# Octonion gated feed-forward with ternary weights, attention bound test, slow fallback

A Trainium2 kernel in raw Bass, and a series of changes to it. Each change is traced through the code, then its result is given.

The kernel walks one list, `units`, on several engines at once: the tensor engine fills bank pair `n % 4` of `acc` for unit n, and the scalar and vector engines finish units n, n - 1 and n - 2. T and S units turn the staged weights into ternary slots of `wg`, `wu` and `wd`; X, G, U and N units carry each group of 256 rows through transform, gate, up and down products. GpSimd computes the inverse deviations and the sums and residues of the hidden values of every U unit but the last, while the SP queue loads `x`, `w_up`, `w_down` and the tables and stores the result. F and R units form a bound whose flag decides whether the rows take a slow path at the end. Counting semaphores, one per kind of step, order all accesses across and within engines.

## The inputs

The reference program's inputs, by name, type and shape:

~~~text
L0_attn_x: float32 [1, 2048, 1024]
L0_ffn_w_gate: float32 [8, 341, 128]
L0_ffn_w_up: float32 [8, 341, 128]
L0_ffn_w_down: float32 [8, 128, 341]
~~~

## The kernel

This version passes the check below. Parts that the changes do not touch are left out, as marked.

~~~python
def octonion_ffn_attention_kernel(nc, x, w_gate, w_up, w_down, dft, lag, out):
    import concourse.bass as bass
    from concourse import mybir
    from contextlib import ExitStack
    F32, F16, I32 = mybir.dt.float32, mybir.dt.float16, mybir.dt.int32
    ALU, ACT, AX = mybir.AluOpType, mybir.ActivationFunctionType, mybir.AxisListType
    P = 128
    ROWS, D = x.shape
    NJ, HB, DB = w_gate.shape
    NC = 3
    CH = -(-HB // NC)
    WIDE = tuple(len(range(c, HB, NC)) for c in range(NC))
    T = 256
    NT = T // P
    G = ROWS // T
    NTILE = ROWS // P
    N_W = NJ * HB * DB
    EPS = 1e-5
    XS = 512.0
    HS = 2.0 ** -7
    POWER = 1.0 / 4096.0
    MARGIN = 112.0
    LAG_SCALE = 16.0
    NL = lag.shape[2]
    NQ = dft.shape[1]
    TOP = 6
    STEPS = 35
    UP_SPECTRAL = (((0, 0, 10), (0, 11, 12), (1, 1, 13), (1, 10, 11), (2, 4, 8), (2, 15, 14), (3, 5, 15), (3, 14, 9)),
                   ((0, 6, 12), (0, 7, 8), (1, 12, 13), (1, 13, 9), (2, 2, 14), (2, 3, 10), (3, 8, 15), (3, 9, 11)))
    UP_TERMS = (((0, 18, 1), (0, 19, 5), (1, 20, 3), (1, 23, 6), (2, 16, 2), (2, 21, 4), (3, 17, 7), (3, 22, 0)),
                ((0, 19, 1), (0, 20, 6), (1, 18, 4), (1, 23, 2), (2, 21, 0), (2, 22, 5), (3, 16, 7), (3, 17, 3)))
    DOWN_SPECTRAL = (((0, 2, 9), (0, 9, 13), (1, 3, 12), (1, 8, 8), (2, 6, 11), (2, 13, 15), (3, 7, 14), (3, 12, 10)),
                     ((0, 0, 15), (0, 11, 8), (1, 1, 9), (1, 10, 14), (2, 4, 13), (2, 15, 10), (3, 5, 11), (3, 14, 12)))
    DOWN_TERMS = (((0, 20, 2), (0, 23, 7), (1, 16, 1), (1, 17, 5), (2, 18, 3), (2, 21, 4), (3, 19, 6), (3, 22, 0)),
                  ((0, 21, 2), (0, 24, 4), (1, 19, 0), (1, 20, 7), (2, 22, 5), (2, 23, 1), (3, 18, 6), (3, 25, 3)))
    UP_EIGHTS = ((16, 0, 1, 1), (17, 1, 3, -1), (20, 4, 2, 1), (22, 6, 2, -1))
    DOWN_EIGHTS = ((16, 0, 4, 1), (20, 4, 2, -1), (22, 6, 2, 1), (24, 0, 2, -1))
    NS, NSD = 24, 26
# ... lines 39 to 55 left out
    N = len(units)
    place = {u: n for n, u in enumerate(units)}
    def rank(kinds):
        return {u: i for i, u in enumerate(u for u in units if u[0] in kinds)}
# ... lines 60 to 63 left out
    LAST = len(u_no) - 1
    halves, free_after = {}, {}
    spare = [(i, None) for i in range(8)]
    for u in units:
# ... lines 68 to 71 left out
            free_after[u[1:3]] = [n for _, n in two if n]
        if u[0] == "N":
            spare += [(halves[u[1], c][u[2]], u) for c in range(NC)]
    sum_at, var_at, rstd_at, norm_at, dot_at = {}, {}, {}, {}, {}
    for g in range(2, G):
        a, b = g - 2, g - 1
        sum_at[place["U", a, 2, 0]], sum_at[place["G", a, 2, 1]] = (g, 0), (g, 1)
        var_at[place["U", a, 2, 1]], var_at[place["F", b]] = (g, 0), (g, 1)
        rstd_at[u_no["U", a, 2, 1]] = g
        norm_at[place["G", b, 0, 1]], norm_at[place["U", b, 0, 1]] = (g, 0), (g, 1)
        dot_at[place["N", b - 1, 0]], dot_at[place["X", g, 0]] = (g, 0), (g, 1)
    dot_at[place["T", 1, 0]], dot_at[place["S", 1]] = (0, 0), (0, 1)
    sum_at[place["G", 0, 0, 0]], sum_at[place["G", 0, 0, 1]] = (1, 0), (1, 1)
    var_at[place["U", 0, 0, 0]], var_at[place["U", 0, 0, 1]] = (1, 0), (1, 1)
    rstd_at[1] = 1
    norm_at[place["U", 0, 1, 0]], norm_at[place["G", 0, 1, 1]] = (1, 0), (1, 1)
    dot_at[place["T", 0, 2]], dot_at[place["T", 1, 2]] = (1, 0), (1, 1)
    bound_at = place["N", G - 2, 1]
    ctx = ExitStack()
    with ctx:
        def sb(name, shape, dt):
            return ctx.enter_context(nc.sbuf_tensor(name, shape, dt))
        def sem(name):
            return ctx.enter_context(nc.semaphore(name))
        wg = sb("wg", [P, NC, NS, P], F16)
        wu = sb("wu", [P, NC, NS, P], F16)
        wd = sb("wd", [CH, NSD, NC, DB], F16)
        xop = sb("xop", [P, 2, 2 * NJ, 2, T], F16)
        hop = sb("hop", [P, 8, 2 * NJ, 2, P], F16)
        hx = sb("hx", [P, 4, 4, T], F32)
# ... lines 102 to 144 left out
        slow_xx = slow[:, 4 * D:6 * D]
        slow_acc = slow[:, 6 * D:7 * D]
        slow_junk = slow[:, 7 * D:8 * D]
        slow_mask = slow[:, 8 * D:9 * D]
        slow_top = slow[:, 9 * D:9 * D + 8]
        slow_neg = slow[:, 9 * D + 8:9 * D + 9]
        slow_st = slow[:, 9 * D + 16:9 * D + 32]
        acc = ctx.enter_context(nc.psum_tensor("acc", [P, 4, 2, 512], F32))
        def bank_pair(n, rows=P):
            return acc[0:rows, n % 4, :, :]
        x_in = [sem(f"x_in{t}") for t in range(NT)]; zx_in = [sem(f"zx_in{t}") for t in range(NT)]
        w_in = [sem(f"w_in{m}") for m in range(3)]; tab_in = sem("tab_in"); out_st = sem("out_st")
        const_done = sem("const_done"); pchain = sem("pchain"); zeroed = sem("zeroed"); row_zero = sem("row_zero"); padded = sem("padded")
        abs_done = [sem(f"abs_done{m}") for m in range(3)]
        total_mm = sem("total_mm"); total_read = sem("total_read"); thr_done = [sem(f"thr_done{m}") for m in range(3)]
        wt_mm = sem("wt_mm"); sign_done = sem("sign_done"); tern_done = sem("tern_done"); pairs_done = sem("pairs_done")
        slots_done = sem("slots_done"); eights_done = sem("eights_done"); scales_done = sem("scales_done")
        x_mm = sem("x_mm"); spec_mm = sem("spec_mm"); term_mm = sem("term_mm"); dft_mm = sem("dft_mm"); lag_mm = sem("lag_mm"); flag_mm = sem("flag_mm")
        copied = sem("copied"); l1_done = sem("l1_done"); y_done = sem("y_done")
        xhi_done = sem("xhi_done"); xhs_done = sem("xhs_done"); xlo_done = sem("xlo_done"); x_ready = sem("x_ready"); fold_done = sem("fold_done")
        silu_done = sem("silu_done"); h_done = sem("h_done"); hhi_done = sem("hhi_done"); h_free = sem("h_free")
        hpair_done = sem("hpair_done"); hs_done = sem("hs_done"); hhs_done = sem("hhs_done"); h_ready = sem("h_ready")
        sum_done = sem("sum_done"); mean_done = sem("mean_done"); var_done = sem("var_done");
        newton = sem("newton"); ln_done = sem("ln_done"); norm_done = sem("norm_done"); dot_done = sem("dot_done")
        power_done = sem("power_done"); bound_done = sem("bound_done"); z_done = sem("z_done"); tail_pair = sem("tail_pair"); tail_sum = sem("tail_sum"); tail_ready = sem("tail_ready"); out_done = sem("out_done")
        chain = sem("chain"); flag_sum = sem("flag_sum"); flag_done = sem("flag_done"); dve_tick = sem("dve_tick")
        s_sem = {n: sem("slow_" + n) for n in ("x_in", "ex_in", "dve", "act", "st", "ob")}
        s_lag = sem("slow_lag"); s_add = sem("slow_add")
        x_rows = x.rearrange("(n p) d -> n p d", p=P)
        out_rows = out.rearrange("(n p) d -> n p d", p=P)
        block = ctx.enter_context(nc.Block())
        def half_of(c_halves, first, level):
            a, b = c_halves
            return hop[0:CH, a:b + 1:b - a, first:first + 4, level, :]
        def by_tile(a):
            return a.rearrange("p i (b t) -> p b i t", t=P)
        @block.sync
        def _(sp):
            for t in range(NT):
                sp.dma_start(xr[:, t, :], x_rows[t, :, :]).then_inc(x_in[t], 16)
            for lo, hi in ((0, 96), (96, 112), (112, 113)):
                if lo == 96:
                    sp.wait_ge(row_zero, 2)
                sp.dma_start(stage[1][lo:hi, :].rearrange("p (j e) -> p j e", j=NJ),
                             w_up[:, NC * lo:NC * hi, :].rearrange("j (p c) d -> p j (c d)", c=NC)).then_inc(w_in[1], 16)
            sp.dma_start(stage[1][113:114, :].rearrange("p (j e) -> p j e", j=NJ)[:, :, 0:2 * DB],
                         w_up[:, NC * 113:HB, :].rearrange("j (p c) d -> p j (c d)", c=2)).then_inc(w_in[1], 16)
            sp.dma_start(down_stage, w_down.rearrange("j o h -> o j h")).then_inc(w_in[2], 16)
            sp.dma_start(dft_sb[:, :, :], dft).then_inc(tab_in, 16)
            sp.dma_start(lag_sb[:, :, :], lag).then_inc(tab_in, 16)
            def load_x(g):
                sp.wait_ge(x_mm, x_no["X", g - 1, 1] + 1)
                sp.wait_ge(dot_done, NT * g)
                for t in range(NT):
                    sp.dma_start(xr[:, t, :], x_rows[NT * g + t, :, :]).then_inc(x_in[t], 16)
            load_x(1)
            load_x(2)
            sp.wait_ge(slots_done, len(t_no))
            sp.wait_ge(eights_done, len(t_no))
            for t in range(NT):
                sp.dma_start(zx[:, t, :], x_rows[t, :, :]).then_inc(zx_in[t], 16)
            for g in range(G):
                for t in range(NT):
                    k = NT * g + t
                    sp.wait_ge(out_done, k + 1)
                    sp.dma_start(out_rows[k, :, :], zx[:, t, :]).then_inc(out_st, 16)
                    if g < G - 1:
                        sp.wait_ge(out_st, 16 * (k + 1))
                        sp.dma_start(zx[:, t, :], x_rows[k + NT, :, :]).then_inc(zx_in[t], 16)
                    if t == 0 and g + 3 < G:
                        load_x(g + 3)
            sp.wait_ge(out_st, 16 * NTILE)
            sp.nop()
        @block.tensor
        def _(pe):
            pe.wait_ge(const_done, 2)
            def bank_free(u):
                kind = u[0]
# ... lines 223 to 228 left out
                elif kind == "X":
                    pe.wait_ge(x_ready, x_no[u] + 1)
                elif kind == "F":
                    pe.wait_ge(bound_done, f_no[u] + 1)
# ... lines 233 to 273 left out
            for n in range(N + 2):
                if n < N:
# ... lines 276 to 279 left out
                    if kind in "GU":
# ... lines 281 to 283 left out
                        if u == ("G", 0, 0, 0):
                            pe.wait_ge(padded, 2)
                        if kind == "G" and u[2:] == (0, 0):
                            pe.wait_ge(x_ready, 2 * u[1] + 2)
# ... lines 288 to 301 left out
                    elif kind == "F":
                        if u[1] == 0:
                            pe.wait_ge(tab_in, 32)
                        pe.wait_ge(fold_done, u[1] + 1)
                        pe.wait_ge(xhs_done, x_no["X", u[1], 0] + 1)
                        for m in range(NQ):
                            for q in range(NQ):
# ... lines 309 to 312 left out
                    elif kind == "T":
                        _, m, c = u
                        if c == 0:
                            pe.wait_ge(w_in[m], 64 if m < 2 else 16)
                        for j in range(NJ):
                            if m < 2:
# ... lines 319 to 324 left out
                    elif kind == "S":
                        pe.wait_ge(abs_done[u[1]], 2 if u[1] == 0 else 1)
                        nc.tensor.matmul(acc[:, n % 4, 0, 0:2], ones[:, :], asum[:, u[1], :], start=True, stop=True).then_inc(total_mm, 1)
                    elif kind == "R":
                        pe.wait_ge(flag_sum, 1)
                        nc.tensor.matmul(acc[:, n % 4, 0, 0:1], ones[:, :], fs[:, :], start=True, stop=True).then_inc(flag_mm, 1)
                if n >= 2:
                    u = units[n - 2]
# ... lines 333 to 342 left out
                                last = nc.tensor.matmul(acc[:, (n - 2) % 4, 1, NL * t:NL * (t + 1)], pw[:, m, P * t:P * (t + 1)], lag_sb[:, m, :],
                                                        start=t == 0 and m == 0, stop=t == NT - 1 and m == NQ - 1)
                        last.then_inc(lag_mm, 1)
        @block.scalar
        def _(act):
            for lo, hi in ((0, 96), (96, 112), (112, 113)):
                if lo == 96:
                    act.wait_ge(row_zero, 1)
                act.dma_start(stage[0][lo:hi, :].rearrange("p (j e) -> p j e", j=NJ),
                              w_gate[:, NC * lo:NC * hi, :].rearrange("j (p c) d -> p j (c d)", c=NC)).then_inc(w_in[0], 16)
            act.dma_start(stage[0][113:114, :].rearrange("p (j e) -> p j e", j=NJ)[:, :, 0:2 * DB],
                          w_gate[:, NC * 113:HB, :].rearrange("j (p c) d -> p j (c d)", c=2)).then_inc(w_in[0], 16)
            def row_sum(g, t):
                k = NT * g + t
                act.wait_ge(x_in[t], 16 * (g + 1))
                if k:
                    act.wait_ge(sum_done, k)
                if g:
                    act.wait_ge(var_done, NT * g)
                nc.scalar.activation(junk[:, :], xr[:, t, :], ACT.Copy, accum_out=sm[:, k:k + 1]).then_inc(sum_done, 1)
                if t == NT - 1:
                    act.wait_ge(sum_done, k + 1)
                    nc.scalar.activation(nm[:, NT * g:NT * g + NT], sm[:, NT * g:NT * g + NT], ACT.Copy, scale=-1.0 / D).then_inc(mean_done, 1)
            def row_var(g, t):
                k = NT * g + t
                act.wait_ge(mean_done, g + 1)
                act.wait_ge(sum_done, NT * g + NT)
                if k:
                    act.wait_ge(var_done, k)
                nc.scalar.activation(junk[:, :], xr[:, t, :], ACT.Square, bias=nm[:, k:k + 1], accum_out=vr[:, k:k + 1]).then_inc(var_done, 1)
            def normalise(g, t):
                k = NT * g + t
                act.wait_ge(ln_done, g + 1)
                nc.scalar.activation(xr[:, t, :], xr[:, t, :], ACT.Identity, bias=nmrs[:, k:k + 1], scale=rs[:, k:k + 1]).then_inc(norm_done, 1)
            def absolute(m):
                act.wait_ge(w_in[m], 64 if m < 2 else 16)
                act.wait_ge(zeroed, 1)
                whole = NJ * NC * DB
                if m == 0:
                    nc.scalar.activation(abs_junk[0:CH, whole // 2:whole], stage[0][0:CH, whole // 2:whole], ACT.Abs, accum_out=asum[0:CH, 0, 1:2]).then_inc(abs_done[0], 1)
                elif m == 1:
                    act.wait_ge(abs_done[0], 2)
                    nc.scalar.activation(abs_junk[0:CH, 0:whole], stage[1][0:CH, :], ACT.Abs, accum_out=asum[0:CH, 1, 0:1]).then_inc(abs_done[1], 1)
                else:
                    act.wait_ge(abs_done[1], 1)
                    nc.scalar.activation(abs_junk[:, 0:NJ * HB], stage[2], ACT.Abs, accum_out=asum[:, 2, 0:1]).then_inc(abs_done[2], 1)
            def signs(n, u):
                _, m, c = u
                k = t_no[u]
                rows, cols = (P, WIDE[c]) if m < 2 else (WIDE[c], DB)
                act.wait_ge(wt_mm, k + 1)
                act.wait_ge(thr_done[m], 1)
                if k >= 2:
                    act.wait_ge(pairs_done, k - 1)
                    act.wait_ge(eights_done, k - 1)
                for b in range(2):
                    nc.scalar.activation(wt[k % 2][0:rows, 4 * b:4 * b + 4, 0:cols],
                                         acc[0:rows, n % 4, b, :].rearrange("p (j d) -> p j d", j=4)[:, :, 0:cols],
                                         ACT.Sign, bias=thr[0:rows, m:m + 1]).then_inc(sign_done, 1)
            def eights(u):
                _, m, c = u
                k = t_no[u]
                act.wait_ge(tern_done, 2 * k + 2)
                for slot, j, count, sign in UP_EIGHTS if m < 2 else DOWN_EIGHTS:
                    if m < 2:
                        dst = (wg, wu)[m][:, c, slot:slot + count, 0:WIDE[c]]
                        src = wt[k % 2][:, j:j + count, 0:WIDE[c]]
                    else:
                        dst = wd[0:WIDE[c], slot:slot + count, c, :]
                        src = wt[k % 2][0:WIDE[c], j:j + count, :]
                    last = nc.scalar.activation(dst, src, ACT.Copy, scale=8.0 * sign)
                last.then_inc(eights_done, 1)
            for n in range(N + 8):
# ... lines 416 to 434 left out
                if n < N:
# ... lines 436 to 444 left out
                    if kind in "GUNX":
# ... lines 446 to 449 left out
                        if kind == "X":
                            act.wait_ge(x_mm, x_no[u] + 1)
                            nc.scalar.activation(pk[:, q % 2, :, :], pair[:, :, T:2 * T], ACT.Copy, scale=XS).then_inc(copied, 1)
                            nc.scalar.activation(xop[:, u[1] % 2, 4 * u[2]:4 * u[2] + 4, 0, :], pair.rearrange("p b (i t) -> p (b i) t", t=T),
                                                 ACT.Copy, scale=XS).then_inc(xhi_done, 1)
                        else:
                            act.wait_ge(spec_mm, prod_no[u] + 1)
                            if kind == "N":
                                nc.scalar.activation(pk[:, q % 2, :, :].rearrange("p y (i t) -> p y i t", t=P),
                                                     pair.rearrange("p y (s t) -> p y s t", t=P)[:, :, 1::2, :], ACT.Copy).then_inc(copied, 1)
                            else:
                                nc.scalar.activation(pk[0:CH, q % 2, :, :], pair[0:CH, :, T:2 * T], ACT.Copy).then_inc(copied, 1)
                    if kind == "F":
                        act.wait_ge(dft_mm, f_no[u] + 1)
                        nc.scalar.activation(pw[:, :, :].rearrange("p m t -> p (m t)"), acc[:, n % 4, 0, :], ACT.Square, scale=POWER).then_inc(power_done, 1)
                    if u == ("T", 1, 0):
                        absolute(1)
                    if u == ("G", 0, 0, 1):
                        absolute(2)
                if 2 <= n < N + 2 and units[n - 2][0] == "G":
                    u = units[n - 2]
                    m = g_no[u]
                    pair = bank_pair(n - 2, CH)
                    act.wait_ge(term_mm, prod_no[u] + 1)
                    if m >= 4:
                        act.wait_ge(h_free, m - 3)
                    if m == 0:
                        act.wait_ge(scales_done, 1)
                        act.wait_ge(abs_done[2], 1)
                    four = pair.rearrange("p b (i t) -> p (b i) t", t=T)
                    if u[3] == 0:
                        nc.scalar.activation(hx[0:CH, m % 4, 0:3, :], four[:, 0:3, :], ACT.Silu, scale=gsc[0:CH, :])
                        nc.scalar.activation(hx[0:CH, m % 4, 3, :], four[:, 3, :], ACT.Silu, scale=ngsc[0:CH, :]).then_inc(silu_done, 1)
                    else:
                        nc.scalar.activation(hx[0:CH, m % 4, :, :], four, ACT.Silu, scale=gsc[0:CH, :]).then_inc(silu_done, 1)
                if 1 <= n <= N:
                    u = units[n - 1]
                    if u[0] == "X":
                        act.wait_ge(y_done, 4 * quad_no[u] + 4)
                        nc.scalar.activation(xop[:, u[1] % 2, NJ + 4 * u[2]:NJ + 4 * u[2] + 4, 0, :],
                                             bank_pair(n - 1).rearrange("p b (i t) -> p (b i) t", t=T), ACT.Copy).then_inc(xhs_done, 1)
                    if u[0] == "T":
                        signs(n - 1, u)
                        eights(u)
                    if u[0] == "N":
                        _, g, t = u
                        k = NT * g + t
                        act.wait_ge(zx_in[t], 16 * (g + 1))
                        nc.scalar.activation(zx[:, t, :], zx[:, t, :], ACT.Identity, bias=nmrs[:, k:k + 1], scale=onep[:, k:k + 1]).then_inc(z_done, 1)
                if n in sum_at:
                    row_sum(*sum_at[n])
                if n in var_at:
                    row_var(*var_at[n])
                if n in norm_at:
                    normalise(*norm_at[n])
            act.wait_ge(flag_done, 1)
            rows_left = act.value_load(flag[0:1, 0:1])
# ... lines 507 to 519 left out
        def _(dve):
            count = [0]
            def link(ins):
                count[0] += 1
                ins.then_inc(chain, 1)
                dve.wait_ge(chain, count[0])
            nc.vector.memset(asum[:, :, :], 0.0).then_inc(zeroed, 1)
            for wm in (wg, wu):
                nc.vector.memset(wm[:, :, :, WIDE[2]:P], 0.0).then_inc(padded, 1)
            dve.wait_ge(padded, 2)
            dve.wait_ge(zeroed, 1)
            def thresholds(n, m):
                dve.wait_ge(total_mm, m + 1)
                nc.vector.tensor_reduce(tot[:, m:m + 1], acc[:, n % 4, 0, 0:2], AX.X, ALU.add).then_inc(total_read, 1)
                dve.wait_ge(total_read, m + 1)
                nc.vector.tensor_scalar_mul(thr[:, m:m + 1], tot[:, m:m + 1], 0.5 / N_W).then_inc(thr_done[m], 1)
                dve.wait_ge(thr_done[m], 1)
            def up_scales():
                nc.vector.tensor_scalar_mul(gsc[:, :], thr[:, 0:1], 0.5 / XS)
                nc.vector.tensor_scalar_mul(ngsc[:, :], thr[:, 0:1], -0.5 / XS)
                link(nc.vector.reciprocal(hsc[:, :], thr[:, 0:1]))
                link(nc.vector.tensor_scalar_mul(nhsc[:, :], hsc[:, :], -HS / (8.0 * XS)))
                nc.vector.tensor_scalar_mul(hsc[:, :], hsc[:, :], HS / (8.0 * XS)).then_inc(scales_done, 1)
                dve.wait_ge(scales_done, 1)
            def out_scales():
                link(nc.vector.tensor_scalar(osc[:, :], thr[:, 0:1], thr[:, 1:2], 2.0 / HS, ALU.mult, ALU.mult))
                link(nc.vector.tensor_tensor(osc[:, :], osc[:, :], thr[:, 2:3], ALU.mult))
                link(nc.vector.tensor_scalar_mul(nosc[:, :], osc[:, :], -1.0))
            def weight_slots(n, u):
# ... lines 549 to 562 left out
                nc.vector.tensor_tensor(s[:, 0:3:2, :, :], two[:, :, 0, :, :], two[:, :, 1, :, :], ALU.add)
                nc.vector.tensor_tensor(s[:, 1:4:2, :, :], two[:, :, 0, :, :], two[:, :, 1, :, :], ALU.subtract).then_inc(pairs_done, 1)
                dve.wait_ge(pairs_done, k + 1)
                for op, (a, alu) in enumerate(((0, ALU.add), (0, ALU.subtract), (1, ALU.add), (1, ALU.subtract))):
# ... lines 567 to 572 left out
            def dot(g, t):
                k = NT * g + t
                dve.wait_ge(norm_done, NT * g + NT)
                if k:
                    dve.wait_ge(dot_done, k)
                nc.vector.scalar_tensor_tensor(dj[:, :], xr[:, t, 0:D // 2], 1.0, xr[:, t, D // 2:D], ALU.mult, ALU.mult,
                                               accum_out=dots[:, k:k + 1]).then_inc(dot_done, 1)
            def bound():
                dve.wait_ge(bound_done, G)
                dve.wait_ge(ln_done, G)
                dve.wait_ge(dot_done, NTILE)
                link(nc.vector.tensor_tensor(hb[:, :], rs[:, :], rs[:, :], ALU.mult))
                link(nc.vector.tensor_scalar(hb[:, :], hb[:, :], -LAG_SCALE * D * EPS, LAG_SCALE * D, ALU.mult, ALU.add))
                link(nc.vector.scalar_tensor_tensor(hb[:, :], dots[:, :], -2.0 * LAG_SCALE, hb[:, :], ALU.mult, ALU.add))
                link(nc.vector.tensor_tensor(hb[:, :], hb[:, :], dmin[:, :], ALU.min))
                link(nc.vector.tensor_scalar(hb[:, :], hb[:, :], MARGIN * LAG_SCALE, None, ALU.is_lt))
                nc.vector.tensor_reduce(fs[:, :], hb[:, :], AX.X, ALU.add).then_inc(flag_sum, 1)
            def quad_parts(n, u):
# ... lines 591 to 597 left out
                else:
                    four = [pair[:, i // 2, T * (i % 2):T * (i % 2 + 1)] for i in range(4)]
                    odd = [pk[0:rows, q % 2, i, :] for i in range(2)]
                    room = [bd[0:rows, q % 2, i, :] for i in range(2)]
                return four, odd, room
            def first_adds(n, u):
                kind, q = u[0], quad_no[u]
                (p0, p1, p2, _), (o1, o3), (b, d) = quad_parts(n, u)
                if kind == "X" and u[2] == 1:
                    b, d = d, b
                dve.wait_ge(copied, q + 1)
                if q >= 2:
                    dve.wait_ge(y_done, 4 * q - 4)
                if kind == "X":
                    nc.vector.scalar_tensor_tensor(b, p2, XS, o3, ALU.mult, ALU.add).then_inc(l1_done, 1)
                    dve.wait_ge(xlo_done, x_no[u] + 1)
                    nc.vector.scalar_tensor_tensor(p1, p0, XS, o1, ALU.mult, ALU.subtract).then_inc(l1_done, 1)
                    nc.vector.scalar_tensor_tensor(d, p2, XS, o3, ALU.mult, ALU.subtract).then_inc(l1_done, 1)
                    dve.wait_ge(l1_done, 4 * q + 2)
                    nc.vector.scalar_tensor_tensor(p0, p0, XS, o1, ALU.mult, ALU.add).then_inc(l1_done, 1)
                else:
                    nc.vector.tensor_tensor(b, p2, o3, ALU.add).then_inc(l1_done, 1)
                    nc.vector.tensor_tensor(p1, p0, o1, ALU.subtract).then_inc(l1_done, 1)
                    nc.vector.tensor_tensor(d, p2, o3, ALU.subtract).then_inc(l1_done, 1)
                    dve.wait_ge(l1_done, 4 * q + 2)
                    nc.vector.tensor_tensor(p0, p0, o1, ALU.add).then_inc(l1_done, 1)
            def second_adds(n, u):
                kind, q = u[0], quad_no[u]
                (p0, p1, p2, p3), _, (b, d) = quad_parts(n, u)
                dve.wait_ge(l1_done, 4 * q + 3)
                if kind == "X" and u[2] == 1:
                    if u[1] > 0:
                        dve.wait_ge(dft_mm, u[1])
                    nc.vector.tensor_tensor(fold1[:, :], p1, b, ALU.add).then_inc(fold_done, 1)
                if kind == "N":
                    nc.vector.tensor_tensor(p3, p1, d, ALU.subtract).then_inc(y_done, 1)
                    dve.wait_ge(l1_done, 4 * q + 4)
                    nc.vector.tensor_tensor(p2, p0, b, ALU.subtract).then_inc(y_done, 1)
                    dve.wait_ge(y_done, 4 * q + 1)
                    nc.vector.tensor_tensor(p1, p1, d, ALU.add).then_inc(y_done, 1)
                    dve.wait_ge(y_done, 4 * q + 2)
                    nc.vector.tensor_tensor(p0, p0, b, ALU.add).then_inc(y_done, 1)
                elif kind == "X":
                    nc.vector.scalar_tensor_tensor(p3, p1, -1.0, d, ALU.mult, ALU.add).then_inc(y_done, 1)
                    dve.wait_ge(l1_done, 4 * q + 4)
                    nc.vector.scalar_tensor_tensor(p2, p0, -1.0, b, ALU.mult, ALU.add).then_inc(y_done, 1)
                    dve.wait_ge(y_done, 4 * q + 1)
                    if u[2] == 1:
                        dve.wait_ge(fold_done, u[1] + 1)
                    nc.vector.tensor_tensor(p1, p1, d, ALU.add).then_inc(y_done, 1)
                    dve.wait_ge(y_done, 4 * q + 2)
                    nc.vector.tensor_tensor(p0, p0, b, ALU.add).then_inc(y_done, 1)
                elif u[3] == 0:
                    nc.vector.scalar_tensor_tensor(p3, p1, -1.0, d, ALU.mult, ALU.subtract).then_inc(y_done, 1)
                    dve.wait_ge(l1_done, 4 * q + 4)
                    nc.vector.scalar_tensor_tensor(p2, p0, -1.0, b, ALU.mult, ALU.subtract).then_inc(y_done, 1)
                    dve.wait_ge(y_done, 4 * q + 1)
                    nc.vector.scalar_tensor_tensor(p1, p1, -1.0, d, ALU.mult, ALU.add).then_inc(y_done, 1)
                    dve.wait_ge(y_done, 4 * q + 2)
                    nc.vector.scalar_tensor_tensor(p0, p0, -1.0, b, ALU.mult, ALU.add).then_inc(y_done, 1)
                else:
                    nc.vector.tensor_tensor(p3, p1, d, ALU.add).then_inc(y_done, 1)
                    dve.wait_ge(l1_done, 4 * q + 4)
                    nc.vector.tensor_tensor(p2, p0, b, ALU.add).then_inc(y_done, 1)
                    dve.wait_ge(y_done, 4 * q + 1)
                    nc.vector.tensor_tensor(p1, p1, d, ALU.subtract).then_inc(y_done, 1)
                    dve.wait_ge(y_done, 4 * q + 2)
                    nc.vector.tensor_tensor(p0, p0, b, ALU.subtract).then_inc(y_done, 1)
            def split_last(v):
                _, g, c, Y = v
# ... lines 668 to 672 left out
                nc.vector.tensor_tensor(four[:, 0:3:2, :], h[:, 0:4:2, :], h[:, 1:4:2, :], ALU.add)
                nc.vector.tensor_tensor(four[:, 1:4:2, :], h[:, 0:4:2, :], h[:, 1:4:2, :], ALU.subtract).then_inc(tail_pair, 1)
                dve.wait_ge(tail_pair, 1)
                nc.vector.tensor_tensor(sums[:, 0:2, :], four[:, 0:2, :], four[:, 2:4, :], ALU.add)
                nc.vector.tensor_tensor(sums[:, 2:4, :], four[:, 0:2, :], four[:, 2:4, :], ALU.subtract).then_inc(tail_sum, 1)
                dve.wait_ge(hhi_done, LAST + 1)
                nc.vector.tensor_tensor(half_of(halves[g, c], 4 * Y, 1), by_tile(h), half_of(halves[g, c], 4 * Y, 0), ALU.subtract)
                dve.wait_ge(hhs_done, LAST + 1)
                dve.wait_ge(tail_sum, 1)
                nc.vector.tensor_tensor(half_of(halves[g, c], NJ + 4 * Y, 1), by_tile(sums), half_of(halves[g, c], NJ + 4 * Y, 0), ALU.subtract).then_inc(tail_ready, 1)
                dve.wait_ge(tail_ready, 1)
            for n in range(N + 2):
                u = units[n] if n < N else ("",)
                kind = u[0]
                if kind == "X":
                    four = bank_pair(n).rearrange("p b (i t) -> p (b i) t", t=T)
                    at = 4 * u[2]
                    dve.wait_ge(xhi_done, x_no[u] + 1)
                    nc.vector.scalar_tensor_tensor(xop[:, u[1] % 2, at:at + 4, 1, :], four, XS, xop[:, u[1] % 2, at:at + 4, 0, :], ALU.mult, ALU.subtract).then_inc(xlo_done, 1)
                if u == ("T", 0, 0):
                    dve.wait_ge(w_in[0], 64)
                    half = NJ * NC * DB // 2
                    nc.vector.tensor_reduce(asum[0:CH, 0, 0:1], stage[0][0:CH, 0:half], AX.X, ALU.add, apply_absolute_value=True).then_inc(abs_done[0], 1)
                    dve.wait_ge(ln_done, 1)
                    nc.vector.tensor_scalar(xr[:, 1, :], xr[:, 1, :], nm[:, 1:2], rs[:, 1:2], ALU.add, ALU.mult).then_inc(norm_done, 1)
                if kind and kind in "GUNX":
                    first_adds(n, u)
                if n >= 2:
                    v = units[n - 2]
                    if v[0] == "U":
                        m = u_no[v]
                        dve.wait_ge(term_mm, prod_no[v] + 1)
                        dve.wait_ge(silu_done, m + 1)
                        nc.vector.scalar_tensor_tensor(hx[0:CH, m % 4, :, :], hx[0:CH, m % 4, :, :], (hsc, nhsc)[v[3]][0:CH, :],
                                                       bank_pair(n - 2, CH).rearrange("p b (i t) -> p (b i) t", t=T), ALU.mult, ALU.mult).then_inc(h_done, 1)
                        if m == LAST:
                            split_last(v)
# ... lines 710 to 714 left out
                        dve.wait_ge(z_done, n_no[v] + 1)
                        nc.vector.scalar_tensor_tensor(res[:, 0, :, :], pair[:, 0, :, :], osc[:, :], res[:, 0, :, :], ALU.mult, ALU.add)
                        nc.vector.scalar_tensor_tensor(res[:, 1, 0:3, :], pair[:, 1, 0:3, :], osc[:, :], res[:, 1, 0:3, :], ALU.mult, ALU.add)
                        nc.vector.scalar_tensor_tensor(res[:, 1, 3, :], pair[:, 1, 3, :], nosc[:, :], res[:, 1, 3, :], ALU.mult, ALU.add).then_inc(out_done, 1)
                    elif v[0] == "F":
                        dve.wait_ge(lag_mm, f_no[v] + 1)
                        nc.vector.tensor_reduce(dmin[:, NT * v[1]:NT * v[1] + NT], acc[:, (n - 2) % 4, 1, :].rearrange("p (t l) -> p t l", t=NT),
                                                AX.X, ALU.min).then_inc(bound_done, 1)
                if kind and kind in "GUNX":
                    second_adds(n, u)
                if kind == "S":
                    thresholds(n, u[1])
                    if u[1] == 0:
                        up_scales()
                    if u[1] == 2:
                        out_scales()
                if kind == "R":
                    dve.wait_ge(flag_mm, 1)
                    nc.vector.tensor_copy(flag[:, :], acc[:, n % 4, 0, 0:1]).then_inc(flag_done, 1)
                if 1 <= n <= N:
                    v = units[n - 1]
                    if v[0] == "X":
                        at = NJ + 4 * v[2]
                        dve.wait_ge(xhs_done, x_no[v] + 1)
                        nc.vector.tensor_tensor(xop[:, v[1] % 2, at:at + 4, 1, :], bank_pair(n - 1).rearrange("p b (i t) -> p (b i) t", t=T),
                                                xop[:, v[1] % 2, at:at + 4, 0, :], ALU.subtract).then_inc(x_ready, 1)
                    if v[0] == "T":
                        weight_slots(n - 1, v)
# ... lines 743 to 751 left out
                    def then(ins):
                        step[0] += 1
                        ins.then_inc(s_sem["dve"], 1)
                        dve.wait_ge(s_sem["dve"], STEPS * n + step[0])
                        dve.sem_inc(dve_tick, 1)
# ... lines 757 to 802 left out
        def _(pool):
            for m in range(2):
                nc.gpsimd.memset(up_stage[m][96:CH, :, 2, :], 0.0).then_inc(row_zero, 1)
                pool.wait_ge(row_zero, m + 1)
            nc.gpsimd.memset(ident[:, :], 0.0).then_inc(pchain, 1)
            nc.gpsimd.memset(ones[:, :], 1.0).then_inc(const_done, 1)
            pool.wait_ge(pchain, 1)
            nc.gpsimd.affine_select(out=ident[:, :], in_=ident[:, :], compare_op=ALU.not_equal, fill=1.0, base=0,
                                    pattern=[[-1, P]], channel_multiplier=1).then_inc(const_done, 1)
            nc.gpsimd.memset(mh[:, :], -0.5).then_inc(pchain, 1)
            pool.wait_ge(pchain, 2)
            def rstd(g):
                two = slice(NT * g, NT * g + NT)
                pool.wait_ge(var_done, NT * g + NT)
                if g:
                    pool.wait_ge(ln_done, g)
                nc.gpsimd.tensor_scalar(vr[:, two], vr[:, two], 1.0 / D, EPS, ALU.mult, ALU.add).then_inc(newton, 1)
                pool.wait_ge(newton, 6 * g + 1)
                nc.gpsimd.tensor_tensor(r0[:, :], vr[:, two], mh[:, :], ALU.pow).then_inc(newton, 1)
                pool.wait_ge(newton, 6 * g + 2)
                nc.gpsimd.tensor_tensor(rr[:, :], r0[:, :], r0[:, :], ALU.mult).then_inc(newton, 1)
                pool.wait_ge(newton, 6 * g + 3)
                nc.gpsimd.tensor_tensor(rr[:, :], rr[:, :], vr[:, two], ALU.mult).then_inc(newton, 1)
                pool.wait_ge(newton, 6 * g + 4)
                nc.gpsimd.tensor_scalar(rr[:, :], rr[:, :], -0.5, 1.5, ALU.mult, ALU.add).then_inc(newton, 1)
                pool.wait_ge(newton, 6 * g + 5)
                nc.gpsimd.tensor_tensor(rs[:, two], r0[:, :], rr[:, :], ALU.mult).then_inc(newton, 1)
                pool.wait_ge(newton, 6 * g + 6)
                nc.gpsimd.tensor_tensor(nmrs[:, two], nm[:, two], rs[:, two], ALU.mult)
                nc.gpsimd.tensor_scalar_add(onep[:, two], rs[:, two], 1.0).then_inc(ln_done, 1)
            rstd(0)
            for u, m in u_no.items():
                if m == LAST:
                    break
                _, g, c, Y = u
                if m in rstd_at:
                    rstd(rstd_at[m])
                h = hx[0:CH, m % 4, :, :]
                pool.wait_ge(h_done, m + 1)
                if m:
                    pool.wait_ge(hs_done, 2 * m)
                nc.gpsimd.tensor_tensor(hs[:, 4:8:2, :], h[:, 0:4:2, :], h[:, 1:4:2, :], ALU.add)
                nc.gpsimd.tensor_tensor(hs[:, 5:8:2, :], h[:, 0:4:2, :], h[:, 1:4:2, :], ALU.subtract).then_inc(hpair_done, 1)
                pool.wait_ge(hpair_done, m + 1)
                if m:
                    pool.wait_ge(h_ready, m)
                nc.gpsimd.tensor_tensor(hs[:, 0:2, :], hs[:, 4:6, :], hs[:, 6:8, :], ALU.add).then_inc(hs_done, 1)
                nc.gpsimd.tensor_tensor(hs[:, 2:4, :], hs[:, 4:6, :], hs[:, 6:8, :], ALU.subtract).then_inc(hs_done, 1)
                pool.wait_ge(hhi_done, m + 1)
                nc.gpsimd.tensor_tensor(half_of(halves[g, c], 4 * Y, 1), by_tile(h), half_of(halves[g, c], 4 * Y, 0), ALU.subtract).then_inc(h_free, 1)
                pool.wait_ge(hhs_done, m + 1)
                pool.wait_ge(hs_done, 2 * m + 2)
                nc.gpsimd.tensor_tensor(half_of(halves[g, c], NJ + 4 * Y, 1), by_tile(hs[:, 0:4, :]), half_of(halves[g, c], NJ + 4 * Y, 0), ALU.subtract).then_inc(h_ready, 1)
def kernel(L0_attn_x, L0_ffn_w_gate, L0_ffn_w_up, L0_ffn_w_down):
    import numpy as _np
# ... lines 858 to 860 left out
    L, P = 1024, 128
# ... lines 862 to 879 left out
    args = [nc.dram_tensor(n, a.shape, _mybir.dt.from_np(a.dtype), kind="ExternalInput").ap() for n, a in arrays.items()]
    out = nc.dram_tensor("out_y", (2048, L), _mybir.dt.float32, kind="ExternalOutput").ap()
# ... lines 882 to 885 left out
~~~

## The check

Each version is built for the chip and then run in the instruction-level simulator with its race detector on. The run must end, and the outputs must be finite and agree with the reference within bounds. A version can fail by a data race (a PSUM bank conflict among them), a semaphore race, a deadlock, NaN or inf, wrong values, a read of memory that it has not written, or a refusal by the build. The simulator fills memory that was never written with NaN and refuses most reads of bytes that still belong to an earlier tile.

## Change 1, to the kernel above

This one passes the check and is taken as given; some later changes start from it.

~~~diff
--- before.py
+++ after.py
@@ -81,11 +81,11 @@
         norm_at[place["G", b, 0, 1]], norm_at[place["U", b, 0, 1]] = (g, 0), (g, 1)
         dot_at[place["N", b - 1, 0]], dot_at[place["X", g, 0]] = (g, 0), (g, 1)
     dot_at[place["T", 1, 0]], dot_at[place["S", 1]] = (0, 0), (0, 1)
-    sum_at[place["G", 0, 0, 0]], sum_at[place["G", 0, 0, 1]] = (1, 0), (1, 1)
-    var_at[place["U", 0, 0, 0]], var_at[place["U", 0, 0, 1]] = (1, 0), (1, 1)
-    rstd_at[1] = 1
-    norm_at[place["U", 0, 1, 0]], norm_at[place["G", 0, 1, 1]] = (1, 0), (1, 1)
-    dot_at[place["T", 0, 2]], dot_at[place["T", 1, 2]] = (1, 0), (1, 1)
+    sum_at[place["U", 0, 0, 1]], sum_at[place["T", 0, 1]] = (1, 0), (1, 1)
+    var_at[place["T", 1, 1]], var_at[place["F", 0]] = (1, 0), (1, 1)
+    rstd_at[2] = 1
+    norm_at[place["U", 0, 1, 1]], norm_at[place["T", 0, 2]] = (1, 0), (1, 1)
+    dot_at[place["X", 1, 0]], dot_at[place["S", 2]] = (1, 0), (1, 1)
     bound_at = place["N", G - 2, 1]
     ctx = ExitStack()
     with ctx:
@@ -154,7 +154,7 @@
             return acc[0:rows, n % 4, :, :]
         x_in = [sem(f"x_in{t}") for t in range(NT)]; zx_in = [sem(f"zx_in{t}") for t in range(NT)]
         w_in = [sem(f"w_in{m}") for m in range(3)]; tab_in = sem("tab_in"); out_st = sem("out_st")
-        const_done = sem("const_done"); pchain = sem("pchain"); zeroed = sem("zeroed"); row_zero = sem("row_zero"); padded = sem("padded")
+        const_done = sem("const_done"); pchain = sem("pchain"); zeroed = sem("zeroed"); row_zero = sem("row_zero"); padded = sem("padded"); table_in = sem("table_in")
         abs_done = [sem(f"abs_done{m}") for m in range(3)]
         total_mm = sem("total_mm"); total_read = sem("total_read"); thr_done = [sem(f"thr_done{m}") for m in range(3)]
         wt_mm = sem("wt_mm"); sign_done = sem("sign_done"); tern_done = sem("tern_done"); pairs_done = sem("pairs_done")
@@ -352,6 +352,9 @@
                               w_gate[:, NC * lo:NC * hi, :].rearrange("j (p c) d -> p j (c d)", c=NC)).then_inc(w_in[0], 16)
             act.dma_start(stage[0][113:114, :].rearrange("p (j e) -> p j e", j=NJ)[:, :, 0:2 * DB],
                           w_gate[:, NC * 113:HB, :].rearrange("j (p c) d -> p j (c d)", c=2)).then_inc(w_in[0], 16)
+            act.wait_ge(const_done, 2)
+            nc.scalar.activation(junk[:, 0:1], ones[:, 0:1], ACT.Silu).then_inc(table_in, 1)
+            act.wait_ge(table_in, 1)
             def row_sum(g, t):
                 k = NT * g + t
                 act.wait_ge(x_in[t], 16 * (g + 1))
~~~

## Change 2, on top of change 1

~~~diff
--- before.py
+++ after.py
@@ -352,8 +352,8 @@
                               w_gate[:, NC * lo:NC * hi, :].rearrange("j (p c) d -> p j (c d)", c=NC)).then_inc(w_in[0], 16)
             act.dma_start(stage[0][113:114, :].rearrange("p (j e) -> p j e", j=NJ)[:, :, 0:2 * DB],
                           w_gate[:, NC * 113:HB, :].rearrange("j (p c) d -> p j (c d)", c=2)).then_inc(w_in[0], 16)
-            act.wait_ge(const_done, 2)
-            nc.scalar.activation(junk[:, 0:1], ones[:, 0:1], ACT.Silu).then_inc(table_in, 1)
+            act.wait_ge(zeroed, 1)
+            nc.scalar.activation(junk[:, 0:1], asum[:, 0, 0:1], ACT.Silu).then_inc(table_in, 1)
             act.wait_ge(table_in, 1)
             def row_sum(g, t):
                 k = NT * g + t
@@ -467,7 +467,7 @@
                         nc.scalar.activation(pw[:, :, :].rearrange("p m t -> p (m t)"), acc[:, n % 4, 0, :], ACT.Square, scale=POWER).then_inc(power_done, 1)
                     if u == ("T", 1, 0):
                         absolute(1)
-                    if u == ("G", 0, 0, 1):
+                    if u == ("G", 0, 0, 0):
                         absolute(2)
                 if 2 <= n < N + 2 and units[n - 2][0] == "G":
                     u = units[n - 2]
~~~

The change makes the early Silu wait on `zeroed` and read `asum[:, 0, 0:1]` in place of `ones`, and moves `absolute(2)` from unit `("G", 0, 0, 1)` to `("G", 0, 0, 0)`. Two things are to be checked: whether `absolute(2)` at its new place finds `stage[2]` loaded and `abs_junk` free, and whether the Silu's read of `asum` is ordered against the vector engine's later `tensor_reduce` into it.

`absolute(2)` carries its own waits: `act.wait_ge(w_in[m], 64 if m < 2 else 16)` for the single load of `stage[2]`, and `act.wait_ge(abs_done[1], 1)`, after which `absolute(1)` is done with `abs_junk`. They travel with the call.

The Silu waits on `zeroed`, so the `asum` bytes it reads are written. The next writer of `asum[0:CH, 0, 0:1]` is the vector engine's `tensor_reduce` at `("T", 0, 0)`. Ahead of it stand `padded` and `zeroed`, counted by that engine itself, and `dve.wait_ge(w_in[0], 64)`. The 64 come from four DMA starts issued before the Silu and say nothing about it. No S unit supplies the edge, because `total_mm` needs `abs_done[0]` at 2 and this reduce is one of the two. No X unit does, because tile 1 of `xr` is normalised only after this reduce. `table_in` is waited on by the scalar engine alone.

Nothing orders the read of `asum` before that write, which is a data race. The value goes only to `junk`, so a chip's outputs would not suffer; the check's rule is broken.

Verdict: it fails with a data race.

Result: the version failed with a data race.

~~~text
RaceCondition: Single-core race (core 0)
WRITE(few) without proper synchronization with prior op READ(few) which is Activation instruction #5, but this WRITE is only synchronized with Activation instructions through #0.
Prior Instruction I-6959 : ACT Activation wait:S[zeroed]>=1 out=[dt.float16@junk_set:[[1024, 128], [1, 1]]] in=[dt.float32@few_set:[[24, 128], [1, 1]], 0, 1, 0] func=ActivationFunctionType.Silu  update:S[table_in]++1
Current Instruction I-8197 : DVE TensorReduce wait:S[w_in0]>=64 out=[dt.float32@few_set:[[24, 114], [1, 1]]] in=[dt.float32@hop_set+7168:[[16384, 114], [1, 1536]]] op=AluOpType.add axis=AxisListType.X apply_absolute_value=True  update:S[abs_done0]++1
~~~

## Change 3, to the kernel above

~~~diff
--- before.py
+++ after.py
@@ -610,6 +610,10 @@
                     dve.wait_ge(y_done, 4 * q - 4)
                 if kind == "X":
                     nc.vector.scalar_tensor_tensor(b, p2, XS, o3, ALU.mult, ALU.add).then_inc(l1_done, 1)
+                    four = bank_pair(n).rearrange("p b (i t) -> p (b i) t", t=T)
+                    at = 4 * u[2]
+                    dve.wait_ge(xhi_done, x_no[u] + 1)
+                    nc.vector.scalar_tensor_tensor(xop[:, u[1] % 2, at:at + 4, 1, :], four, XS, xop[:, u[1] % 2, at:at + 4, 0, :], ALU.mult, ALU.subtract).then_inc(xlo_done, 1)
                     dve.wait_ge(xlo_done, x_no[u] + 1)
                     nc.vector.scalar_tensor_tensor(p1, p0, XS, o1, ALU.mult, ALU.subtract).then_inc(l1_done, 1)
                     nc.vector.scalar_tensor_tensor(d, p2, XS, o3, ALU.mult, ALU.subtract).then_inc(l1_done, 1)
@@ -684,11 +688,6 @@
             for n in range(N + 2):
                 u = units[n] if n < N else ("",)
                 kind = u[0]
-                if kind == "X":
-                    four = bank_pair(n).rearrange("p b (i t) -> p (b i) t", t=T)
-                    at = 4 * u[2]
-                    dve.wait_ge(xhi_done, x_no[u] + 1)
-                    nc.vector.scalar_tensor_tensor(xop[:, u[1] % 2, at:at + 4, 1, :], four, XS, xop[:, u[1] % 2, at:at + 4, 0, :], ALU.mult, ALU.subtract).then_inc(xlo_done, 1)
                 if u == ("T", 0, 0):
                     dve.wait_ge(w_in[0], 64)
                     half = NJ * NC * DB // 2
@@ -724,7 +723,7 @@
                     second_adds(n, u)
                 if kind == "S":
                     thresholds(n, u[1])
-                    if u[1] == 0:
+                    if u[1] == 1:
                         up_scales()
                     if u[1] == 2:
                         out_scales()
~~~

The change moves the vector instruction that counts `xlo_done` into `first_adds`, after the add into `b`, and calls `up_scales` at the second S unit instead of the first. Two things are to be checked: whether that instruction still reads all of `four` before any part is overwritten, and whether `scales_done` is signalled before the vector engine waits on work that depends on it.

The moved instruction reads `four`, both banks of the unit's pair. The add now ahead of it writes `b`, a part of `bd`, and the first write into the pair, `p1`, still follows `dve.wait_ge(xlo_done, x_no[u] + 1)`. The values in `four` are intact.

The add itself has lost a wait. For an X unit the scalar engine issues two copies: one into `pk`, counted by `copied`, then one of the whole `pair` into `xop`, counted by `xhi_done`. Of the scalar engine's counts the add waits only on `dve.wait_ge(copied, q + 1)`; it reads `p2`, `pair[:, 1, 0:256]`, on 128 partitions. The second copy reads that same bank, and `xhi_done` is awaited one instruction too late. The Trainium skill's PSUM page makes even two reads by different engines in one bank and quadrant a collision, so a chip is harmed too.

`up_scales` closes: it needs `thr[:, 0:1]` from the first S unit. Before its first `scales_done` wait the scalar engine passes `row_sum(1, 0)`, which needs `dot_done` at 2, and `dot(0, 1)` belongs to the second S unit.

Verdict: it fails with a data race.

Result: the version failed with a data race.

~~~text
PsumBankConflict: PSUM bank conflict (core 0): DVE READ(acc) and the earlier Activation READ(acc) both use PSUM bank 5, partitions 0-31, and nothing orders them: the earlier instruction is Activation instruction #19 and engine DVE is only synchronized with Activation instructions through #18. Two engines may not access one 2048-byte PSUM bank within the same 32-partition quadrant at the same time, reads included and whether or not their bytes overlap (here partitions 0-127 on Activation and 0-127 on DVE): the bank is one single-ported RAM per partition and the hardware does not arbitrate. On trn2 the NEFF runs to completion and NRT reports TRAINIUM_NC_ERROR_TYPE_PSUM_COLLISION (NRT_EXEC_COMPLETED_WITH_ERR, code 1004), a colliding read can return corrupted data and a colliding Activation or DVE write is mostly dropped; measured for every pairing of a PE write, an Activation read or write and a DVE read or write in one block, clean across quadrants and across banks. Order the two with a semaphore wait, or put them on different banks. (neuron-cc's scheduler fences such pairs, in a pass concourse does not run; Tile serializes the accesses to each PSUM bank.)
[cut]
~~~

## Change 4, on top of change 1

This one passes the check and is taken as given; later changes start from it.

~~~diff
--- before.py
+++ after.py
@@ -182,6 +182,7 @@
         def _(sp):
             for t in range(NT):
                 sp.dma_start(xr[:, t, :], x_rows[t, :, :]).then_inc(x_in[t], 16)
+            sp.wait_ge(w_in[0], 64)
             for lo, hi in ((0, 96), (96, 112), (112, 113)):
                 if lo == 96:
                     sp.wait_ge(row_zero, 2)
@@ -352,9 +353,6 @@
                               w_gate[:, NC * lo:NC * hi, :].rearrange("j (p c) d -> p j (c d)", c=NC)).then_inc(w_in[0], 16)
             act.dma_start(stage[0][113:114, :].rearrange("p (j e) -> p j e", j=NJ)[:, :, 0:2 * DB],
                           w_gate[:, NC * 113:HB, :].rearrange("j (p c) d -> p j (c d)", c=2)).then_inc(w_in[0], 16)
-            act.wait_ge(const_done, 2)
-            nc.scalar.activation(junk[:, 0:1], ones[:, 0:1], ACT.Silu).then_inc(table_in, 1)
-            act.wait_ge(table_in, 1)
             def row_sum(g, t):
                 k = NT * g + t
                 act.wait_ge(x_in[t], 16 * (g + 1))
@@ -462,12 +460,14 @@
                                                      pair.rearrange("p y (s t) -> p y s t", t=P)[:, :, 1::2, :], ACT.Copy).then_inc(copied, 1)
                             else:
                                 nc.scalar.activation(pk[0:CH, q % 2, :, :], pair[0:CH, :, T:2 * T], ACT.Copy).then_inc(copied, 1)
+                    if u == ("X", 0, 1):
+                        eights(units[0])
                     if kind == "F":
                         act.wait_ge(dft_mm, f_no[u] + 1)
                         nc.scalar.activation(pw[:, :, :].rearrange("p m t -> p (m t)"), acc[:, n % 4, 0, :], ACT.Square, scale=POWER).then_inc(power_done, 1)
                     if u == ("T", 1, 0):
                         absolute(1)
-                    if u == ("G", 0, 0, 1):
+                    if u == ("G", 0, 0, 0):
                         absolute(2)
                 if 2 <= n < N + 2 and units[n - 2][0] == "G":
                     u = units[n - 2]
@@ -493,7 +493,8 @@
                                              bank_pair(n - 1).rearrange("p b (i t) -> p (b i) t", t=T), ACT.Copy).then_inc(xhs_done, 1)
                     if u[0] == "T":
                         signs(n - 1, u)
-                        eights(u)
+                        if n > 1:
+                            eights(u)
                     if u[0] == "N":
                         _, g, t = u
                         k = NT * g + t
@@ -727,7 +728,7 @@
                     second_adds(n, u)
                 if kind == "S":
                     thresholds(n, u[1])
-                    if u[1] == 0:
+                    if u[1] == 1:
                         up_scales()
                     if u[1] == 2:
                         out_scales()
~~~

## Change 5, on top of change 4

~~~diff
--- before.py
+++ after.py
@@ -81,11 +81,11 @@
         norm_at[place["G", b, 0, 1]], norm_at[place["U", b, 0, 1]] = (g, 0), (g, 1)
         dot_at[place["N", b - 1, 0]], dot_at[place["X", g, 0]] = (g, 0), (g, 1)
     dot_at[place["T", 1, 0]], dot_at[place["S", 1]] = (0, 0), (0, 1)
-    sum_at[place["U", 0, 0, 1]], sum_at[place["T", 0, 1]] = (1, 0), (1, 1)
-    var_at[place["T", 1, 1]], var_at[place["F", 0]] = (1, 0), (1, 1)
-    rstd_at[2] = 1
-    norm_at[place["U", 0, 1, 1]], norm_at[place["T", 0, 2]] = (1, 0), (1, 1)
-    dot_at[place["X", 1, 0]], dot_at[place["S", 2]] = (1, 0), (1, 1)
+    sum_at[place["G", 0, 0, 0]], sum_at[place["G", 0, 0, 1]] = (1, 0), (1, 1)
+    var_at[place["U", 0, 0, 0]], var_at[place["U", 0, 0, 1]] = (1, 0), (1, 1)
+    rstd_at[1] = 1
+    norm_at[place["U", 0, 1, 0]], norm_at[place["G", 0, 1, 1]] = (1, 0), (1, 1)
+    dot_at[place["T", 0, 2]], dot_at[place["T", 1, 2]] = (1, 0), (1, 1)
     bound_at = place["N", G - 2, 1]
     ctx = ExitStack()
     with ctx:
@@ -353,6 +353,9 @@
                               w_gate[:, NC * lo:NC * hi, :].rearrange("j (p c) d -> p j (c d)", c=NC)).then_inc(w_in[0], 16)
             act.dma_start(stage[0][113:114, :].rearrange("p (j e) -> p j e", j=NJ)[:, :, 0:2 * DB],
                           w_gate[:, NC * 113:HB, :].rearrange("j (p c) d -> p j (c d)", c=2)).then_inc(w_in[0], 16)
+            act.wait_ge(const_done, 2)
+            nc.scalar.activation(junk[:, 0:1], ones[:, 0:1], ACT.Silu).then_inc(table_in, 1)
+            act.wait_ge(table_in, 1)
             def row_sum(g, t):
                 k = NT * g + t
                 act.wait_ge(x_in[t], 16 * (g + 1))
~~~

The change returns the second group's statistics, `normalise` and `dot` calls to the first kernel's units, with `rstd_at[1] = 1`, and restores the early Silu from `ones` into `junk`. Two things are to be checked: whether the waits on `var_done` and `ln_done` can be met with `up_scales` at the second S unit, and whether the Silu's accesses to `ones` and `junk` are ordered by `const_done` and `table_in`.

`rstd(1)` now runs on GpSimd ahead of U number 1 and waits for `var_done` at 4 and `ln_done` at 1. Counts 3 and 4 are `row_var` at `("U", 0, 0, 0)` and `("U", 0, 0, 1)`. GpSimd arrives after `h_done` 1, so after the first Silu of a G unit, which waits on `scales_done`. That wait comes two iterations after `("G", 0, 0, 0)`, and in that unit's own iteration `row_sum(1, 0)` already waits for `x_in[0]` at 32, hence `load_x(1)`, hence `dot_done` at 2. `dot(0, 1)` is the vector engine's work at the second S unit. These places are the printed kernel's, which passes, so S 1 is reached without that Silu, and `up_scales` there closes no cycle. `normalise` then gets `ln_done` at 2.

`const_done` takes 1 from the memset of `ones` and 1 from the `affine_select`, both on GpSimd and ahead of `rstd(0)`, so 2 covers `ones` and needs no scalar work. `act.wait_ge(table_in, 1)` completes the write of `junk` before `row_sum` or `row_var` writes it.

Verdict: it passes the check.

Result: the version passed the check.
